# A change to a kernel

A Trainium2 kernel in raw Bass. Each change is traced through the code before it is run; then its result is given, and at the end why.

## The inputs

From the reference program:

~~~python
kernel_name = 'mk_lm_tower_d2_tok_ids512_r4_b8dcfc'
~~~

The reference program's inputs, by name, type and shape:

~~~text
x: int32 [2, 1024]
L0_tok_emb_2: float32 [25000, 128]
L0_tok_emb_3: float32 [25000, 128]
L0_tok_emb_4: float32 [25000, 128]
L0_tok_proj_w: float32 [128, 384]
L0_tok_proj_b: float32 [128]
L0_attn_W_Q: float32 [8, 128, 16]
L0_attn_W_K: float32 [8, 128, 16]
L0_attn_W_V: float32 [8, 128, 16]
L0_attn_W_G: float32 [128, 128]
L0_attn_W_O: float32 [128, 128]
L0_attn_gn_weight: float32 [128]
L0_attn_gn_bias: float32 [128]
L0_ffn_Wr: float32 [8, 128]
L0_ffn_br: float32 [8]
L0_ffn_W1: float32 [8, 128, 256]
L0_ffn_b1: float32 [8, 256]
L0_ffn_W2: float32 [8, 256, 128]
L0_ffn_b2: float32 [8, 128]
L1_attn_Wq: float32 [8, 128, 128]
L1_attn_bq: float32 [8, 128]
L1_attn_Wk: float32 [8, 128, 128]
L1_attn_bk: float32 [8, 128]
L1_attn_Wv: float32 [8, 128, 128]
L1_attn_bv: float32 [8, 128]
L1_attn_Wo: float32 [1024, 128]
L1_ffn_gamma_norm: float32 [128]
L1_ffn_Wq_w: float32 [128, 16384]
L1_ffn_Wq_b: float32 [16384]
L1_ffn_Wkv_w: float32 [128, 2048]
L1_ffn_Wkv_b: float32 [2048]
L1_ffn_aw1_w: float32 [1024, 100]
L1_ffn_aw1_b: float32 [100]
L1_ffn_aw2_w: float32 [100, 100]
L1_ffn_aw2_b: float32 [100]
L1_ffn_wz_g1: float32 [16384]
L1_ffn_wz_w1: float32 [16384, 256]
L1_ffn_wz_b1: float32 [256]
L1_ffn_wz_g2: float32 [256]
L1_ffn_wz_w2: float32 [256, 128]
L1_ffn_wz_b2: float32 [128]
~~~

## The kernel

This version passes the check below. Parts that the changes do not touch are left out, as marked.

~~~python
from contextlib import ExitStack
import numpy as np
import concourse.bass as bass
from concourse import mybir
F32 = mybir.dt.float32
F32R = mybir.dt.float32r
PARTS = ((0, 0), (0, 1), (1, 0))
BF16 = mybir.dt.bfloat16
I32 = mybir.dt.int32
U32 = mybir.dt.uint32
ALU = mybir.AluOpType
ACT = mybir.ActivationFunctionType
AX = mybir.AxisListType
P = 128
B, S, D = 2, 1024, 128
# ... lines 16 to 25 left out
NQ = -(-G * GH // QH)
# ... lines 27 to 29 left out
START = 1
# ... lines 31 to 43 left out
class Core:
# ... lines 45 to 57 left out
    def start(self):
        engines = (self.nc.sync, self.nc.gpsimd, self.nc.vector, self.nc.tensor, self.nc.scalar)
        for n, sem in enumerate(self.primed):
# ... lines 61 to 65 left out
class Norm:
    def __init__(self, core, h, ident, xT, psT, l2=False, xr=None, room=None, lift=None):
# ... lines 68 to 81 left out
        self.turned = core.sem("norm_turned")
# ... lines 83 to 85 left out
    def vector(self, e, meanwhile=None):
# ... lines 87 to 94 left out
        def sum_squares():
            for i, tiles in enumerate(halves):
# ... lines 97 to 130 left out
    def scalar(self, e):
# ... lines 132 to 141 left out
        for g in range(NT // 4):
            e.wait_ge(self.turned, START + g + 1)
# ... lines 144 to 151 left out
    def turn(self, e, g):
# ... lines 153 to 157 left out
        mm.then_inc(self.turned, 1)
# ... lines 159 to 161 left out
def embed(nc, io, keep):
    GT = 4
    with ExitStack() as ctx:
# ... lines 165 to 183 left out
        masked, turned, rows_ready, projected, h_ready = (
            m.sem(n) for n in ("masked", "turned", "rows_ready", "projected", "h_ready"))
# ... lines 186 to 204 left out
        def _(e):
# ... lines 206 to 230 left out
            for g in range(NT // GT):
                e.wait_ge(gathered[g], 16 * 3 * GT)
                for i in range(GT):
                    t, u = g * GT + i, i % 2
                    if t >= 2:
                        e.wait_ge(turned, START + t - 1)
# ... lines 237 to 242 left out
        def _(e):
            def turn(t, u):
# ... lines 245 to 248 left out
                mm.then_inc(turned, 1)
# ... lines 250 to 263 left out
        def _(e):
            for t in range(NT):
                e.wait_ge(turned, START + t + 1)
                e.wait_ge(projected, START + max(0, t - 1))
                nc.scalar.copy(rowsT[:, t % 2].rearrange("p n d -> p (n d)"), ps_t[:, t % 2, 0:3 * D]).then_inc(rows_ready, 1)
def retention(nc, io, keep):
    h, ident, xT = keep["h"], keep["ident"], keep["xT"]
    U = B * H
    K = U * TB
    LAG = 7
    with ExitStack() as ctx:
# ... lines 275 to 305 left out
        names = ("pool_chain dve_chain dist_ready proj_ready proj_used q_ready k_ready vg_ready vg_used part_made rest_made "
                 "scores_ready max_ready exped decay_ready decayed turned high_ready0 high_ready1 low_ready0 low_ready1 "
# ... lines 308 to 324 left out
        def _(e):
            for i, src in enumerate(("WQ", "WQ_rot", "WK", "WK_rot")):
# ... lines 327 to 337 left out
            for n in range(U):
# ... lines 339 to 341 left out
                for which in range(2):
                    for j, pair in enumerate(SCORE_PARTS):
# ... lines 344 to 377 left out
        def _(e):
# ... lines 379 to 405 left out
            def turn(k):
                e.wait_ge(s["decayed"], START + k + 1)
                for half in range(2):
# ... lines 409 to 411 left out
                    mm.then_inc(s["turned"], 1)
# ... lines 413 to 468 left out
        def _(e):
# ... lines 470 to 486 left out
            def exponentials(k):
                n, b, hh, i = unit(k)
                e.wait_ge(s["turned"], START + max(0, 2 * (k - 3)))
# ... lines 490 to 492 left out
            def high(k):
# ... lines 494 to 496 left out
                for half in range(2):
                    e.wait_ge(s["turned"], START + 2 * k + half + 1)
# ... lines 499 to 526 left out
        def _(e):
            c = Chain(e, s["dve_chain"])
            norm.vector(e)
            for n, (ready, tables) in enumerate((("q_ready", xpos_q_in), ("k_ready", xpos_k_in))):
# ... lines 531 to 603 left out
def experts(nc, io, keep):
    h, ident, xT = keep["h"], keep["ident"], keep["xT"]
    with ExitStack() as ctx:
# ... lines 607 to 651 left out
        def _(e):
# ... lines 653 to 680 left out
            def hidden(c, x):
# ... lines 682 to 688 left out
                for k in range(2):
                    for j, (w_part, x_part) in enumerate(PARTS):
# ... lines 691 to 784 left out
def attention(nc, io, keep):
    h, ident, xT = keep["h"], keep["ident"], keep["xT"]
    U = B * H
    K = U * TB
    LAG = 7
    SCALE = float(D) ** -0.5
    with ExitStack() as ctx:
        m = Core(nc, ctx, "mha")
        psS = m.ps("psS", [P, 2, 2, BANK])
        psT = m.ps("psT", [P, 2, BANK])
        psO = m.ps("psO", [P, 2, BANK])
        probs = m.sb("probs", [P, 4, S])
        room = probs[:].rearrange("p a s -> p (a s)")
        xr = m.sb("xr", [P, 2, NT * P], F32R)
        norm = Norm(m, h, ident, xT, psT, xr=xr, lift=1.0,
                    room=[room[:, i * NT * D:(i + 1) * NT * D].rearrange("p (t d) -> p t d", t=NT) for i in range(2)])
        probsT = m.sb("probsT", [P, 2, TB, S], F32R)
        wqT, wkT, wvT, wo = (m.sb(n, [P, H, D]) for n in ("wqT", "wkT", "wvT", "wo"))
        bq, bk, bv = (m.sb(n, [P, H]) for n in ("bq", "bk", "bv"))
        bv_wide = m.sb("bv_wide", [P, H, P])
        mean = m.sb("mean", [P, 2, H])
        wqk = m.sb("wqk", [P, 2, H * D], F32R)
        wvo = m.sb("wvo", [P, H * D])
        bvo = m.sb("bvo", [P, H * D])
        bqk = m.sb("bqk", [P, H])
        keys = m.sb("keys", [P, 2, 2, S], F32R)
        v_full = m.sb("v_full", [P, S])
        v = m.sb("v", [P, 2, 2, S], F32R)
        outT = m.sb("outT", [P, S])
        negmax = m.sb("negmax", [P, TB])
        total = m.sb("total", [P, TB])
        inv = m.sb("inv", [P, TB])
        names = ("qk_summed qk_mean q_centred k_centred bv_widened folded wqk_high wqk_ready bqk_ready wvo_ready bvo_ready "
                 "keys_made keys_high keys_ready v_made v_full_ready v_high v_ready scores_ready max_ready exped inv_ready normed "
                 "turned high_ready0 high_ready1 low_ready0 low_ready1 spent0 spent1 out_kept out_turned out_added").split()
        s = {n: m.sem(n) for n in names}
        weights_in = m.sem("weights_in")
        m.start()
        block = ctx.enter_context(nc.Block())
        head_of = lambda j: slice(j * D, (j + 1) * D)
# ... lines 825 to 830 stand in the diff
            return [(b, c) for b in range(B) for c in range(2) if step == (b + 1) * H * TB + 4 * c + 5]
        @block.sync
        def _(e):
            for dst, src in ((wqT, "Wq_heads"), (wkT, "Wk_heads"), (bq, "bq_cols"), (bk, "bk_cols"), (bv, "bv_heads"), (wvT, "Wv_heads"), (wo, "Wo")):
                e.dma_start(dst[:], io[src]).then_inc(weights_in, 16)
        @block.gpsimd
        def _(e):
            wide = lambda a: a.unsqueeze(2).to_broadcast([P, H, D])
            e.wait_ge(weights_in, 112)
            nc.gpsimd.tensor_copy(bv_wide[:], bv[:].unsqueeze(2).to_broadcast([P, H, P])).then_inc(s["bv_widened"], 1)
            e.wait_ge(s["qk_mean"], START + 2)
            nc.gpsimd.tensor_tensor(wqT[:], wqT[:], wide(mean[:, 0]), ALU.add).then_inc(s["q_centred"], 1)
            nc.gpsimd.tensor_tensor(wkT[:], wkT[:], wide(mean[:, 1]), ALU.add).then_inc(s["k_centred"], 1)
            def low_values(n, half):
                e.wait_ge(s["v_high"], START + 2 * n + half + 1)
                nc.gpsimd.tensor_tensor(v[:, n % 2, 1, chunk(half)], v_full[:, chunk(half)], v[:, n % 2, 0, chunk(half)].bitcast(F32),
                                        ALU.subtract).then_inc(s["v_ready"], 1)
            low_values(0, 0)
            low_values(0, 1)
            for step in range(K):
                e.wait_ge(s["inv_ready"], START + step + 1)
                nc.gpsimd.tensor_scalar(probs[:, step % 4], probs[:, step % 4], inv[:, step % TB:step % TB + 1], None, ALU.mult
                                        ).then_inc(s["normed"], 1)
                if step >= 1 and makes_values(step - 1):
                    low_values(*makes_values(step - 1))
        @block.tensor
        def _(e):
            def fold():
                e.wait_ge(s["q_centred"], START + 1)
                e.wait_ge(s["bv_widened"], START + 1)
                for j in range(H):
                    mm = e.matmul(psO[:, j // 4, j % 4 * D:(j % 4 + 1) * D], bv_wide[:, j], wo[:, j], start=True, stop=True)
                mm.then_inc(s["folded"], 1)
                for j in range(H):
                    mm = e.matmul(psS[:, 1, j // 4, j % 4 * D:(j % 4 + 1) * D], wvT[:, j], wo[:, j], start=True, stop=True)
                mm.then_inc(s["folded"], 1)
                e.wait_ge(s["k_centred"], START + 1)
                for j in range(H):
                    mm = e.matmul(psS[:, 0, j // 4, j % 4 * D:(j % 4 + 1) * D], wkT[:, j], wqT[:, j], start=True, stop=True)
                mm.then_inc(s["folded"], 1)
            def fold_bias():
                e.wait_ge(norm.xT_ready, START + NT // 4)
                for j in range(H):
                    mm = e.matmul(psT[:, 0, j:j + 1], wqT[:, j], bk[:, j:j + 1], start=True, stop=True)
                mm.then_inc(s["folded"], 1)
            def make_keys(n, c, dst):
                for j, (w_part, x_part) in enumerate(PARTS):
                    mm = e.matmul(dst, wqk[:, w_part, head_of(n % H)], xr[:, x_part, n // H * S + c * BANK:n // H * S + (c + 1) * BANK],
                                  start=(j == 0), stop=(j == 2))
                mm.then_inc(s["keys_made"], 1)
            def make_values(n, half, dst):
                for j in range(4):
                    t = n // H * TB + 4 * half + j
                    mm = e.matmul(dst[:, j * D:(j + 1) * D], xT[:, t * P:(t + 1) * P], wvo[:, head_of(n % H)], start=True, stop=True)
                mm.then_inc(s["v_made"], 1)
            def score(k):
                n, i = k // TB, k % TB
                if i == 0:
                    e.wait_ge(s["keys_ready"], START + 2 * n + 2)
                if k >= 2:
                    e.wait_ge(s["exped"], START + k - 1)
                for c in range(2):
                    for j, (q_part, k_part) in enumerate(PARTS):
                        mm = e.matmul(psS[:, k % 2, c, :], xr[:, q_part, n // H * S + i * P:n // H * S + (i + 1) * P],
                                      keys[:, n % 2, k_part, chunk(c)], start=(j == 0), stop=(j == 2))
# ... lines 896 to 903 stand in the diff
            def gather(step):
                n, c, q = (step - LAG) // TB, (step - LAG) % TB // 4, (step - LAG) % 4
                b, hh = n // H, n % H
                if q == 0:
                    for half in range(2):
                        e.wait_ge(s[f"low_ready{half}"], START + n * TB + 4 * c + 4)
                    e.wait_ge(s["v_ready"], START + 2 * n + 2)
                    if hh == 0 and b > 0:
                        e.wait_ge(s["out_kept"], START + 2 * (b - 1) + c + 1)
                for t in (2 * q, 2 * q + 1):
                    for v_part, p_part in PARTS:
                        mm = e.matmul(psO[:, c, :], v[:, n % 2, v_part, t * D:(t + 1) * D], probsT[:, p_part, t, chunk(c)],
                                      start=(hh == 0 and t == 0 and (v_part, p_part) == PARTS[0]),
                                      stop=(hh == H - 1 and t == TB - 1 and (v_part, p_part) == PARTS[2]), skip_group_check=True)
                if q == 3:
                    mm.then_inc(s[f"spent{c}"], 1)
            def turn_out(b, c):
                e.wait_ge(s["out_kept"], START + 2 * b + c + 1)
                for j in range(4):
                    mm = e.transpose(psT[:, 0, j * P:(j + 1) * P], outT[:, c * BANK + j * P:c * BANK + (j + 1) * P], ident[:])
                mm.then_inc(s["out_turned"], 1)
            fold()
            norm.tensor(e)
            fold_bias()
            e.wait_ge(norm.xr_ready, START + NT // 4)
            e.wait_ge(s["wqk_ready"], START + 1)
            e.wait_ge(s["wvo_ready"], START + 1)
            for c in range(2):
                make_keys(0, c, psS[:, 0, c, :])
            e.wait_ge(s["bvo_ready"], START + 1)
            for half in range(2):
                make_values(0, half, psO[:, half, :])
            e.wait_ge(s["bqk_ready"], START + 1)
            e.wait_ge(s["keys_ready"], START + 2)
            score(0)
            score(1)
# ... lines 940 to 951 stand in the diff
                    turn(step - 2)
                if step + 2 < K:
                    score(step + 2)
                if makes_keys(step):
                    n, c = makes_keys(step)
                    e.wait_ge(s["low_ready0"], START + max(0, step - 1))
                    make_keys(n, c, psT[:, 0, :])
                if makes_values(step):
                    n, half = makes_values(step)
                    e.wait_ge(s["low_ready0"], START + max(0, step - 1))
                    make_values(n, half, psT[:, 0, :])
                for b, c in adds_out(step):
                    e.wait_ge(s["low_ready0"], START + min(K, step - 1))
                    turn_out(b, c)
        @block.scalar
        def _(e):
            def high_keys(n, c, src):
                e.wait_ge(s["keys_made"], START + 2 * n + c + 1)
                e.activation(keys[:, n % 2, 0, chunk(c)], src, ACT.Identity, bias=bqk[:, n % H:n % H + 1]).then_inc(s["keys_high"], 1)
            def high_values(n, half):
                e.wait_ge(s["v_full_ready"], START + 2 * n + half + 1)
                e.copy(v[:, n % 2, 0, chunk(half)], v_full[:, chunk(half)]).then_inc(s["v_high"], 1)
            def exponentials(k):
                if k >= 4:
                    e.wait_ge(s["turned"], START + 2 * (k - 3))
                e.wait_ge(s["max_ready"], START + k + 1)
                e.activation(probs[:, k % 4], psS[:, k % 2].rearrange("p a b -> p (a b)"), ACT.Exp, bias=negmax[:, k % TB:k % TB + 1],
                             accum_out=total[:, k % TB:k % TB + 1]).then_inc(s["exped"], 1)
            def high(k):
# ... lines 981 to 988 stand in the diff
                e.wait_ge(s[f"spent{c}"], START + (b + 1) * H)
                if b > 0:
                    e.wait_ge(s["out_turned"], START + 2 * (b - 1) + c + 1)
                e.copy(outT[:, chunk(c)], psO[:, c, :]).then_inc(s["out_kept"], 1)
            norm.scalar(e)
            e.wait_ge(s["folded"], START + 3)
            e.copy(bvo[:], psO[:].rearrange("p a b -> p (a b)")).then_inc(s["bvo_ready"], 1)
            e.activation(wqk[:, 0], psS[:, 0].rearrange("p a b -> p (a b)"), ACT.Copy, scale=SCALE).then_inc(s["wqk_high"], 1)
            e.wait_ge(s["bqk_ready"], START + 1)
            for c in range(2):
                high_keys(0, c, psS[:, 0, c, :])
            for half in range(2):
                high_values(0, half)
            for step in range(K + 14):
                if step < K:
                    exponentials(step)
                for b, c in closes(step):
                    keep_out(b, c)
                if 2 <= step <= K + 1:
                    high(step - 2)
                if step >= 1 and makes_values(step - 1):
                    high_values(*makes_values(step - 1))
                if makes_keys(step):
                    high_keys(*makes_keys(step), psT[:, 0, :])
        @block.vector
        def _(e):
            def means():
                e.wait_ge(weights_in, 112)
                e.tensor_reduce(mean[:, 0], wqT[:], AX.X, ALU.add).then_inc(s["qk_summed"], 1)
                e.tensor_reduce(mean[:, 1], wkT[:], AX.X, ALU.add).then_inc(s["qk_summed"], 1)
                e.wait_ge(s["qk_summed"], START + 2)
                e.tensor_scalar(mean[:, 0], mean[:, 0], -1.0, None, ALU.mult).then_inc(s["qk_summed"], 1)
                e.wait_ge(s["qk_summed"], START + 3)
                e.tensor_tensor(mean[:, 0], mean[:, 0], bq[:], ALU.add).then_inc(s["qk_summed"], 1)
                e.wait_ge(s["qk_summed"], START + 4)
                e.tensor_scalar(mean[:, 0], mean[:, 0], 1.0 / D, None, ALU.mult).then_inc(s["qk_mean"], 1)
                e.tensor_scalar(mean[:, 1], mean[:, 1], -1.0 / D, None, ALU.mult).then_inc(s["qk_mean"], 1)
            def low_keys(n, c, src):
                e.wait_ge(s["keys_high"], START + 2 * n + c + 1)
                e.scalar_tensor_tensor(keys[:, n % 2, 1, chunk(c)], src, bqk[:, n % H:n % H + 1], keys[:, n % 2, 0, chunk(c)].bitcast(F32),
                                       ALU.add, ALU.subtract).then_inc(s["keys_ready"], 1)
            def full_values(n, half, src):
                e.wait_ge(s["v_made"], START + 2 * n + half + 1)
                if n > 0:
                    e.wait_ge(s["v_ready"], START + 2 * (n - 1) + half + 1)
                e.tensor_tensor(v_full[:, chunk(half)].rearrange("p (t d) -> p t d", t=4), src.rearrange("p (t d) -> p t d", t=4),
                                bvo[:, head_of(n % H)].unsqueeze(1).to_broadcast([P, 4, D]), ALU.add).then_inc(s["v_full_ready"], 1)
            def maxima(k):
                e.wait_ge(s["scores_ready"], START + k + 1)
                e.tensor_reduce(negmax[:, k % TB:k % TB + 1], psS[:, k % 2].rearrange("p a b -> p (a b)"), AX.X, ALU.max,
                                negate=True).then_inc(s["max_ready"], 1)
            def invert(k):
                e.wait_ge(s["exped"], START + k + 1)
                if k >= TB:
                    e.wait_ge(s["normed"], START + k - TB + 1)
# ... lines 1044 to 1050 stand in the diff
                                    ALU.subtract).then_inc(s[f"low_ready{half}"], 1)
            def add_out(b, c):
                t = b * TB + 4 * c
                e.wait_ge(s["out_turned"], START + 2 * b + c + 1)
                e.tensor_tensor(h[:, t:t + 4], psT[:, 0, :].rearrange("p (t d) -> p t d", t=4), h[:, t:t + 4], ALU.add).then_inc(s["out_added"], 1)
            norm.vector(e, means)
            e.wait_ge(s["wqk_high"], START + 1)
            e.scalar_tensor_tensor(wqk[:, 1], psS[:, 0].rearrange("p a b -> p (a b)"), SCALE, wqk[:, 0].bitcast(F32),
                                   ALU.mult, ALU.subtract).then_inc(s["wqk_ready"], 1)
            e.tensor_copy(wvo[:], psS[:, 1].rearrange("p a b -> p (a b)")).then_inc(s["wvo_ready"], 1)
            e.wait_ge(s["folded"], START + 4)
            e.tensor_scalar(bqk[:], psT[:, 0, 0:H], SCALE, None, ALU.mult).then_inc(s["bqk_ready"], 1)
            for c in range(2):
                low_keys(0, c, psS[:, 0, c, :])
            e.wait_ge(s["bvo_ready"], START + 1)
            for half in range(2):
                full_values(0, half, psO[:, half, :])
            maxima(0)
            for step in range(K + 14):
                if step + 1 < K:
                    maxima(step + 1)
                if 2 <= step <= K + 1:
                    low(step - 2)
                if step < K:
                    invert(step)
                if makes_keys(step):
                    low_keys(*makes_keys(step), psT[:, 0, :])
                if makes_values(step):
                    full_values(*makes_values(step), psT[:, 0, :])
                for b, c in adds_out(step):
                    add_out(b, c)
def latent(nc, io, keep):
    h, ident, xT = keep["h"], keep["ident"], keep["xT"]
    HL = QH * L
    NS = 2 * G * GH
    CH = 4
    with ExitStack() as ctx:
        m = Core(nc, ctx, "lat")
        ps_h = m.ps("ps_h", [P, 2, 2, BANK])
        ps_s = m.ps("ps_s", [P, 2, BANK])
        ps_t = m.ps("ps_t", [P, BANK])
# ... lines 1092 to 1123 left out
        with ExitStack() as early:
# ... lines 1125 to 1199 left out
            def _(e):
# ... lines 1201 to 1259 left out
                for g in range(G):
                    if g >= 4:
                        e.wait_ge(kv_ready, START + 2 * (g - 3))
                    for i, u in enumerate((uk, uv)):
# ... lines 1264 to 1287 left out
                for i, (first, end) in enumerate(pieces(0)):
# ... lines 1289 to 1293 left out
            def _(e):
# ... lines 1295 to 1315 left out
                for i, (first, end) in enumerate(pieces(0)):
# ... lines 1317 to 1319 left out
            def _(e):
# ... lines 1321 to 1380 left out
                for g in range(G):
                    e.wait_ge(kv_made, START + g + 1)
                    for i, (dst, ws, bias_cols) in enumerate(((kcT, wsk, bk), (vcT, wsv, bv_cols))):
# ... lines 1384 to 1403 left out
                for i, (first, end) in enumerate(pieces(0)):
# ... lines 1405 to 1408 left out
        with ExitStack() as late:
            m2 = Core(nc, late, "latm")
            K = B * NS
            LEAD = 8
# ... lines 1413 to 1417 left out
            attT = m2.sb("attT", [ROWS, 2, 2, BANK], F32R)
            sums = m2.sb("sums", [P, 2, 2, 4])
            inv = m2.sb("inv", [P, 2, 2, 4])
            newton = m2.sb("newton", [P, 2, 4])
            spread = m2.sb("spread", [P, 4, P])
            hT = m2.sb("hT", [P, 2, 2, BANK])
            th = m2.sb("th", [P, 2, BANK])
            pre = m2.sb("pre", [P, 4, D])
            tx = m2.sb("tx", [P, 4, D])
            res = m2.sb("res", [P, 2, 4, D])
            names = ("scores_ready topped shifted exped summed inv_ready weighted copied turned attT_high attT_ready z_ready squared zz_added added "
                     "h_kept g2_scaled tail_chain norm_made norm_kept norm_inverted spread_ready wide_ready h_scaled h_biased th_ready h1_ready "
                     "h1_squared power_made power_kept power_inverted res_made pre_ready tx_ready res_out").split()
            s.update({n: m2.sem(n) for n in names})
            stored = m2.sem("stored")
            rows_in = [m2.sem(f"rows{i}_in") for i in range(2)]
            m2.start()
            block = late.enter_context(nc.Block())
            FIVES = B * NQ
            group = lambda q, j: q // NQ * G + (q % NQ * QH + j) // GH
            runs = lambda q: [(j, max(i for i in range(heads_of(q)) if group(q, i) == group(q, j)) + 1) for j in range(heads_of(q))
                              if j == 0 or group(q, j) != group(q, j - 1)]
            blocks = [(q, c) for q in range(FIVES - 2) for c in range(2)] + [(q, c) for c in range(2) for q in (FIVES - 2, FIVES - 1)]
            steps = [(q, c, j) for q, c in blocks for j in range(heads_of(q))]
            first_step = lambda q, c: steps.index((q, c, 0))
            begins = [first_step(q, 0) for q in range(FIVES)] + [K]
            adds = lambda n: sum(1 for q, c, j in steps[:n] if j < QH - 1)
            KT = 4 * len(blocks)
            tile_of = lambda k: blocks[k // 4] + (k % 4,)
            heads_in = lambda k: heads_of(tile_of(k)[0])
            first_tile = lambda q, c: 4 * blocks.index((q, c))
            scored_at = []
            for k in range(KT):
                q, c, i = tile_of(k)
                behind = k >= 4 and heads_in(k - 4) < QH
                scored_at.append(first_step(q, c) - ((6, 6, 5, 4) if behind else (8, 7, 5, 4))[i])
            scored = lambda n: [k for k in range(KT) if scored_at[k] == n]
            last_scored = lambda n: max(k for k in range(KT) if scored_at[k] <= n)
            finished = lambda n: [k - 1 for k in scored(n) if k > 0] + [KT - 1] * (n == scored_at[KT - 1] + 1)
            wk_at = {min(begins[q - 1], scored_at[first_tile(q, 0)]) - 1: q for q in range(1, FIVES)}
            share_at = {}
            for q in range(1, FIVES):
                for i in range(len(pieces(q))):
                    share_at[begins[q - 1] + ((1, 3) if q == FIVES - 1 else (3, 4, 8) if full(q - 1) else (1, 2, 4))[i]] = (q, i)
            wq_at = {(begins[q - 1] - 7 if q > 1 else 1 - LEAD): q for q in range(1, FIVES)}
            vc_at = {begins[q - 1] + (1 if full(q - 1) and q < FIVES - 1 else -1): q for q in range(1, FIVES)}
            width = lambda n: ROWS if full(steps[n][0]) and steps[n][2] < QH - 1 else L
            pieces_before = lambda q: sum(len(pieces(i)) for i in range(q))
            copied_by = lambda k: sum(1 for i in range(k) if heads_in(i) == QH)
            units = [(b, c) for b in range(B) for c in range(2)]
            MIDDLE = {"norm": 0, "root": 3, "spread": 20, "wide": 30, "scale": 30, "tanh": 31, "gate": 33, "square": 34,
                      "power": 40, "power_root": 43, "result": 60, "pre": 60, "out_tanh": 60, "out": 63}
            ENDING = ({"norm": 506, "root": 506, "spread": 506, "wide": 507, "scale": 507, "tanh": 507, "gate": 508, "square": 508,
                       "power": 509, "power_root": 509, "result": 510, "pre": 511, "out_tanh": 511, "out": 511},
                      {"norm": 512, "root": 512, "spread": 512, "wide": 513, "scale": 513, "tanh": 513, "gate": 513, "square": 513,
                       "power": 514, "power_root": 514, "result": 514, "pre": 515, "out_tanh": 515, "out": 516})
            STEPS = 4
            END = K + 8
            def when(b, c, stage):
                if b == 0:
                    return NS + 2 * QH + 1 + (0 if stage in ("norm", "root") else 14 * QH * c) + MIDDLE[stage]
                return ENDING[c][stage]
            def due(n, stage):
                return [(i, b, c) for i, (b, c) in enumerate(units) if when(b, c, stage) == n]
            def rooting(n, stage):
                done = []
                for i, (b, c) in enumerate(units):
                    since = n - when(b, c, stage)
                    if b == 0 and since % QH == 0 and 0 <= since // QH < STEPS:
                        done.append((i, since // QH))
                    if b == 1:
                        done += [(i, step) for step in range(STEPS) if since == 0]
                return done
            def spare_bank(n):
                return ps_s[:, (last_scored(n) + (1 if scored(n) else 0)) % 2]
            def free_from(n):
                return n + 1 if scored(n) else n + 2
            def side(n, b, c):
                return spare_bank(n) if b == 0 else ps_s[:, c]
            def result_bank(n, b, c):
                return spare_bank(n) if b == 0 else (ps_s[:, 1], ps_z[:])[c]
            half_done = lambda b, c: max(n for n, (q, half, j) in enumerate(steps) if (q // NQ, half) == (b, c)) + 1
            def kept_in(n):
                return [c for b, c in units if n == half_done(b, c)]
            @block.sync
            def _(e):
                def load(q):
                    u = q % 2
# ... lines 1506 to 1521 left out
                for q in range(FIVES):
                    if full(q):
                        move_rows(q)
                    if q + 2 < FIVES:
# ... lines 1526 to 1533 left out
            def _(e):
# ... lines 1535 to 1537 left out
                    nc.gpsimd.tensor_tensor(wq[:], wq_in[:, q % 2], gamma_row[:].unsqueeze(1).to_broadcast([P, QH, P]),
                                            ALU.mult).then_inc(s["wq_scaled"], 1)
                def centre_wq(q):
                    e.wait_ge(s["wq_mean"], START + q + 1)
                    nc.gpsimd.tensor_tensor(wq[:], wq[:], wq_sum[:, 1].unsqueeze(2).to_broadcast([P, QH, P]),
                                            ALU.add).then_inc(s["wq_ready"], 1)
                def scale_vc(q):
                    e.wait_ge(s["share_made"], START + pieces_before(max(0, q - 1)))
                    for j, end in runs(q):
                        g = group(q, j)
                        last = nc.gpsimd.tensor_tensor(vcg[:, q % 2, j:end], vcT[:, g:g + 1, :].to_broadcast([P, end - j, L]),
                                                       g1[:, q % NQ, j:end].unsqueeze(2).to_broadcast([P, end - j, L]), ALU.mult)
                    last.then_inc(s["vcg_ready"], 1)
                def weight(k):
                    u, n = k % 3, heads_in(k)
                    e.wait_ge(s["inv_ready"], START + k + 1)
                    if k >= SLOTS:
                        e.wait_ge(s["turned"], START + first_step(*tile_of(k - 4)[:2]))
                    nc.gpsimd.tensor_tensor(
                        att[:, k % SLOTS].rearrange("p (j l) -> p j l", j=QH)[:, 0:n, 0:L], sc[:, u, 0:n * L].rearrange("p (j l) -> p j l", j=n),
                        tot[:, u, 0:n].unsqueeze(2).to_broadcast([P, n, L]), ALU.mult).then_inc(s["weighted"], 1)
                def add_squares(n):
                    b, c = n // NS, steps[n][1]
                    dst = zz[:, b, c * BANK:(c + 1) * BANK]
                    e.wait_ge(s["squared"], START + n + 1)
                    if n % NS in (0, QH):
                        nc.gpsimd.tensor_copy(dst, zsq[:, n % 2]).then_inc(s["zz_added"], 1)
                    else:
                        e.wait_ge(s["zz_added"], START + n)
                        nc.gpsimd.tensor_tensor(dst, dst, zsq[:, n % 2], ALU.add).then_inc(s["zz_added"], 1)
                def spread_norm(i, c):
                    e.wait_ge(s["norm_inverted"], START + i + 1)
                    e.wait_ge(s["wide_ready"], START + i)
                    nc.gpsimd.tensor_tensor(spread[:], ident[:].unsqueeze(1).to_broadcast([P, 4, P]),
                                            inv[:, 0, c].unsqueeze(2).to_broadcast([P, 4, P]), ALU.mult).then_inc(s["spread_ready"], 1)
                for n in range(-LEAD, END):
                    for k in finished(n):
                        weight(k)
                    if 1 <= n <= K:
                        add_squares(n - 1)
                    if n in vc_at:
# ... lines 1579 to 1586 stand in the diff
            def _(e):
                c = Chain(e, s["tail_chain"])
                def shift(k):
                    n = heads_in(k)
                    src = ps_s[:, k % 2, 0:n * L].rearrange("p (j l) -> p j l", j=n)
                    e.wait_ge(s["scores_ready"], START + k + 1)
                    e.tensor_reduce(top[:, k % 2, 0:n], src, AX.X, ALU.max).then_inc(s["topped"], 1)
                    e.wait_ge(s["topped"], START + k + 1)
                    if k >= 3:
                        e.wait_ge(s["weighted"], START + k - 2)
                        e.wait_ge(s["copied"], START + copied_by(k - 2))
                    e.tensor_tensor(sc[:, k % 3, 0:n * L].rearrange("p (j l) -> p j l", j=n), src,
                                    top[:, k % 2, 0:n].unsqueeze(2).to_broadcast([P, n, L]), ALU.subtract).then_inc(s["shifted"], 1)
                def total(k):
                    u, n = k % 3, heads_in(k)
                    e.wait_ge(s["exped"], START + k + 1)
                    e.tensor_reduce(tot[:, u, 0:n], sc[:, u, 0:n * L].rearrange("p (j l) -> p j l", j=n), AX.X, ALU.add).then_inc(s["summed"], 1)
                    e.wait_ge(s["summed"], START + k + 1)
                    e.reciprocal(tot[:, u, 0:n], tot[:, u, 0:n]).then_inc(s["inv_ready"], 1)
                def low(n):
                    w = width(n)
                    e.wait_ge(s["attT_high"], START + n + 1)
                    e.tensor_tensor(attT[0:w, n % 2, 1], ps_t[0:w, :], attT[0:w, n % 2, 0].bitcast(F32), ALU.subtract).then_inc(s["attT_ready"], 1)
                def mean_wq(q):
                    e.wait_ge(s["wq_scaled"], START + q + 1)
                    e.tensor_reduce(wq_sum[:, 0], wq[:], AX.X, ALU.add).then_inc(s["wq_summed"], 1)
                    e.wait_ge(s["wq_summed"], START + q + 1)
                    e.scalar_tensor_tensor(wq_sum[:, 1], wq_sum[:, 0], -1.0 / D, bq[:, q % NQ, :],
                                           ALU.mult, ALU.add).then_inc(s["wq_mean"], 1)
                def low_wk(q, bank):
                    e.wait_ge(s["wk_high"], START + q + 1)
                    cols = slice(0, heads_of(q) * L)
                    e.tensor_tensor(wk[:, q % 2, 1, cols], bank[:, cols], wk[:, q % 2, 0, cols].bitcast(F32), ALU.subtract).then_inc(s["wk_ready"], 1)
                def low_share(q, i, bank):
                    j, end = pieces(q)[i]
                    cols = slice(j * FF2, end * FF2)
                    e.wait_ge(s["share_high"], START + pieces_before(q) + i + 1)
                    e.tensor_tensor(share[0:L, q % 2, 1, cols], bank[0:L, 0:(end - j) * FF2], share[0:L, q % 2, 0, cols].bitcast(F32),
                                    ALU.subtract).then_inc(s["share_ready"], 1)
                def inverse_root(which, halves, step, floor, done):
                    x, y, tmp = sums[:, which, halves], inv[:, which, halves], newton[:, halves]
# ... lines 1628 to 1665 left out
                        last = e.tensor_scalar(hT[:, half, f], hT[:, half, f], b1[:, f:f + 1], None, ALU.add)
                    last.then_inc(s["h_biased"], 1)
                def gate(i, half):
                    e.wait_ge(s["th_ready"], START + i + 1)
                    e.scalar_tensor_tensor(hT[:, half], th[:], 1.0, hT[:, half], ALU.add, ALU.mult).then_inc(s["h1_ready"], 1)
                def project(i, half, bank):
                    e.wait_ge(s["res_made"], START + i + 1)
                    e.wait_ge(s["power_inverted"], START + i + 1)
                    e.wait_ge(s["res_out"], START + i)
                    for t in range(4):
                        last = e.scalar_tensor_tensor(pre[:, t], bank[:, t * D:(t + 1) * D], inv[:, 1, half, t:t + 1], b2[:], ALU.mult, ALU.add)
                    last.then_inc(s["pre_ready"], 1)
                def finish(i, b, half):
                    e.wait_ge(s["tx_ready"], START + i + 1)
                    if i >= 2:
                        e.wait_ge(stored, 16 * 2)
                    c.then(e.scalar_tensor_tensor(pre[:], tx[:], 1.0, pre[:], ALU.add, ALU.mult))
                    e.scalar_tensor_tensor(res[:, half], pre[:], 0.5, h[:, b * TB + 4 * half:b * TB + 4 * half + 4], ALU.mult, ALU.add
                                           ).then_inc(s["res_out"], 1)
                for n in range(-LEAD, END):
                    for k in scored(n)[:-1]:
                        shift(k)
                        total(k - 1)
                    for k in scored(n)[-1:]:
                        shift(k)
                    if n in wk_at:
                        low_wk(wk_at[n], spare_bank(n))
                    if n in share_at:
                        low_share(*share_at[n], spare_bank(n))
                    for i, b, half in due(n, "norm"):
                        if b == 0:
                            keep_norm(i, half, side(n, b, half)[:, 4 * half:])
                    for i, b, half in due(n, "power"):
                        if b == 0:
                            keep_power(i, half, side(n, b, half))
                    for i, b, half in due(n, "scale"):
                        if b == 0:
                            scale_h(i, half, side(n, b, half))
                    for i, b, half in due(n, "pre"):
                        project(i, half, result_bank(n, b, half))
                    for k in finished(n)[-1:]:
# ... lines 1707 to 1714 stand in the diff
                        if b == 1:
                            keep_norm(i, half, side(n, b, half))
                    for i, step in rooting(n, "root"):
                        root_of_norm(i, *units[i], step)
                    for i, b, half in due(n, "scale"):
                        if b == 1:
                            scale_h(i, half, side(n, b, half))
                    for i, b, half in due(n, "gate"):
                        gate(i, half)
                    for i, b, half in due(n, "power"):
                        if b == 1:
                            keep_power(i, half, side(n, b, half))
                    for i, step in rooting(n, "power_root"):
                        root_of_power(i, units[i][1], step)
                    for i, b, half in due(n, "out"):
                        finish(i, b, half)
            @block.scalar
            def _(e):
                def exponentials(k):
                    cols = slice(0, heads_in(k) * L)
                    e.wait_ge(s["shifted"], START + k + 1)
                    e.activation(sc[:, k % 3, cols], sc[:, k % 3, cols], ACT.Exp).then_inc(s["exped"], 1)
                def copy_last(k):
                    if heads_in(k) < QH:
                        return
                    e.wait_ge(s["inv_ready"], START + k + 1)
                    if k >= SLOTS:
                        e.wait_ge(s["turned"], START + first_step(*tile_of(k - 4)[:2]))
                    e.activation(att[:, k % SLOTS].rearrange("p (j l) -> p j l", j=QH)[:, 0:QH - 1, L:ROWS],
                                 sc[:, k % 3, (QH - 1) * L:HL].rearrange("p (j l) -> p j l", j=QH - 1),
                                 ACT.Copy, scale=tot[:, k % 3, QH - 1:QH]).then_inc(s["copied"], 1)
                def high(n):
                    w = width(n)
                    e.wait_ge(s["turned"], START + n + 1)
                    if n >= 2:
                        e.wait_ge(s["z_ready"], START + n - 1)
                    e.copy(attT[0:w, n % 2, 0], ps_t[0:w, :]).then_inc(s["attT_high"], 1)
                def square(n):
                    e.wait_ge(s["z_ready"], START + n + 1)
                    if n >= 2:
# ... lines 1755 to 1762 left out
                def high_share(q, i, bank):
                    j, end = pieces(q)[i]
                    e.wait_ge(s["share_made"], START + pieces_before(q) + i + 1)
                    if q >= 2:
                        e.wait_ge(s["added"], START + adds(begins[q - 1]))
# ... lines 1768 to 1784 left out
                for n in range(-LEAD, END):
# ... lines 1786 to 1809 left out
            def _(e):
# ... lines 1811 to 1825 left out
                def score(k):
# ... lines 1827 to 1832 left out
                    for i, (x_part, w_part) in enumerate(PARTS):
# ... lines 1834 to 1850 left out
                def turn(n):
# ... lines 1852 to 1859 left out
                    mm.then_inc(s["turned"], 1)
# ... lines 1861 to 1881 left out
                def reduce_heads(n):
# ... lines 1883 to 1885 left out
                    for i, (v_part, a_part) in enumerate(PARTS):
# ... lines 1887 to 1922 left out
                for n in range(-LEAD, END):
                    for made in (n - 2, n - 1):
                        if made >= -LEAD and free_from(made) == n:
# ... lines 1926 to 1954 left out
def layout(inputs):
# ... lines 1956 to 1962 left out
    for n, (first, last) in enumerate(((1, 0), (1, 1), (2, 1))):
# ... lines 1964 to 2031 left out
~~~

## The check

Each version is built for the chip and then run in the instruction-level simulator with its race detector on. The run must end, and the outputs must be finite and agree with the reference within bounds. A version can fail by a data race, a semaphore race, a deadlock, NaN or inf, wrong values, a read of memory that it has not written, or a refusal by the build. The simulator fills memory that was never written with NaN and refuses most reads of bytes that still belong to an earlier tile.

## Change 1, to the kernel above

~~~diff
--- before.py
+++ after.py
@@ -825,6 +825,7 @@
         chunk = lambda c: slice(c * BANK, (c + 1) * BANK)
         makes_keys = lambda step: (step // TB + 1, step % TB // 2 - 1) if step < K - TB and step % TB in (2, 4) else None
         makes_values = lambda step: ((step + 2) // TB, (step + 2) % TB // 2) if TB <= step + 2 < K and (step + 2) % TB in (0, 2) else None
+        halves_of = lambda k: (1, 0) if makes_keys(k + 1) or makes_values(k + 1) else (0, 1)
         def closes(step):
             return [(b, c) for b in range(B) for c in range(2) if step == (b + 1) * H * TB + 4 * c + 3]
         def adds_out(step):
@@ -896,8 +897,14 @@
                 mm.then_inc(s["scores_ready"], 1)
             def turn(k):
                 e.wait_ge(s["normed"], START + k + 1)
-                for half in range(2):
+                for half in halves_of(k):
                     e.wait_ge(s[f"low_ready{half}"], START + k)
+                    if half == 0 and makes_keys(k + 1):
+                        n, c = makes_keys(k + 1)
+                        e.wait_ge(s["keys_ready"], START + 2 * n + c + 1)
+                    if half == 0 and makes_values(k + 1):
+                        n, i = makes_values(k + 1)
+                        e.wait_ge(s["v_full_ready"], START + 2 * n + i + 1)
                     for j in range(4):
                         mm = e.transpose(psT[:, half, j * P:(j + 1) * P], probs[:, k % 4, (4 * half + j) * P:(4 * half + j + 1) * P], ident[:])
                     mm.then_inc(s["turned"], 1)
@@ -940,12 +947,6 @@
             for step in range(K + 14):
                 if LAG <= step < K + LAG:
                     gather(step)
-                if step >= 1 and makes_keys(step - 1):
-                    n, c = makes_keys(step - 1)
-                    e.wait_ge(s["keys_ready"], START + 2 * n + c + 1)
-                if step >= 1 and makes_values(step - 1):
-                    n, half = makes_values(step - 1)
-                    e.wait_ge(s["v_full_ready"], START + 2 * n + half + 1)
                 for b, c in adds_out(step - 1):
                     e.wait_ge(s["out_added"], START + 2 * b + c + 1)
                 if 2 <= step <= K + 1:
@@ -981,8 +982,8 @@
                 n, i = k // TB, k % TB
                 if i % 4 == 0 and n > 0:
                     e.wait_ge(s[f"spent{i // 4}"], START + n)
-                for half in range(2):
-                    e.wait_ge(s["turned"], START + 2 * k + half + 1)
+                for nth, half in enumerate(halves_of(k)):
+                    e.wait_ge(s["turned"], START + 2 * k + nth + 1)
                     e.copy(probsT[:, 0, 4 * half:4 * half + 4, i * P:(i + 1) * P], psT[:, half, :].rearrange("p (j s) -> p j s", j=4)
                            ).then_inc(s[f"high_ready{half}"], 1)
             def keep_out(b, c):
@@ -1044,7 +1045,7 @@
                 e.reciprocal(inv[:, k % TB:k % TB + 1], total[:, k % TB:k % TB + 1]).then_inc(s["inv_ready"], 1)
             def low(k):
                 i = k % TB
-                for half in range(2):
+                for half in halves_of(k):
                     high, rest = (probsT[:, part, 4 * half:4 * half + 4, i * P:(i + 1) * P] for part in range(2))
                     e.wait_ge(s[f"high_ready{half}"], START + k + 1)
                     e.tensor_tensor(rest, psT[:, half, :].rearrange("p (j s) -> p j s", j=4), high.bitcast(F32),
@@ -1579,8 +1580,8 @@
                         scale_vc(vc_at[n])
                     if n in wq_at:
                         scale_wq(wq_at[n])
-                    if n - 2 in wq_at:
-                        centre_wq(wq_at[n - 2])
+                    if n - 3 in wq_at:
+                        centre_wq(wq_at[n - 3])
                     for i, b, c in due(n, "spread"):
                         spread_norm(i, c)
             @block.vector
@@ -1707,8 +1708,8 @@
                         total(k)
                     if 0 <= n + 1 < K:
                         low(n + 1)
-                    if n - 1 in wq_at:
-                        mean_wq(wq_at[n - 1])
+                    if n - 2 in wq_at:
+                        mean_wq(wq_at[n - 2])
                     if n == -LEAD:
                         e.tensor_tensor(w2[:], w2[:], g2[:].unsqueeze(2).to_broadcast([P, 2, D]), ALU.mult).then_inc(s["g2_scaled"], 1)
                     for i, b, half in due(n, "norm"):
~~~

### Trace

1. The hunks, in order.
- Attention helpers: new `halves_of(k)`, giving (1, 0) when `makes_keys(k + 1)` or `makes_values(k + 1)` holds.
- Tensor `turn(k)`: half order from `halves_of`; the `keys_ready` / `v_full_ready` waits now sit in front of half 0 (psT bank 0).
- Tensor loop: the same two waits leave the top of the step.
- Scalar `high(k)`: same order, with `turned` counted by `nth`.
- Vector `low(k)`: same order.
- Latent gpsimd loop: `centre_wq` goes from `n - 2 in wq_at` to `n - 3` (wq, `wq_mean`, `wq_ready`).
- Latent vector loop: `mean_wq` goes from `n - 1 in wq_at` to `n - 2` (wq_sum, `wq_scaled`, `wq_mean`).

2. `halves_of` indices, TB = S/P = 8. `makes_keys` holds at step%8 in (2, 4), `makes_values` at step%8 in (6, 0). `turn(k)` runs at step k+2, so k+1 is step-1, the same index the removed waits used. First trip k=0: `makes_keys(1)` and `makes_values(1)` are None, so (0, 1). Middle k=9: `makes_keys(10)` = (2, 0), so (1, 0). Last k=K-1: `makes_keys(K)` fails `step < K - TB` and `makes_values(K)` fails `step + 2 < K`. Every step at which a removed wait fired lies inside `2 <= step <= K + 1`, so none is lost.

3. Can half 1 of `turn` overwrite anything? Keys and values go to `psT[:, 0, :]`; half 1 is the other bank. Its old reader is `low(k-1)`, closed by `e.wait_ge(s[f"low_ready{half}"], START + k)`. For half 0 the new wait comes before the transposes. At k=9 it is `keys_ready` START+5, which `low_keys(2, 0)` supplies after its `keys_high` wait, so scalar and vector are both done with bank 0. For values, `v_full_ready` marks the only PSUM reader.

4. Does `turned` still name the right half? Tensor, `high` and `low` all follow `halves_of(k)`. For k=9, START+19 means half 1 and START+20 half 0, and `high` waits 2*9+0+1 and 2*9+1+1. The Trainium skill states that MATMULs complete in program order, so the count follows issue. `exponentials(13)` waits START+20, both halves of turn 9. `make_keys` waits `low_ready0` START+step-1, a count per half that the order leaves alone.

5. Could the attention order block? At tensor step 11, half 0 waits for `low_keys` of step 10. Vector reaches it after `maxima(11)`, `low(8)` and `invert(10)`; scalar reaches `high_keys` after `high(8)`. None of these needs turn 9, and `score(12)` was issued before the keys. `turn_out` falls at step%8 of 5 or 1, with `out_added` still waited at the next step's top. This half of the change holds.

6. Latent: the chain for one q is `scale_wq` -> `mean_wq` -> `centre_wq` -> `wq_ready` -> wk matmul -> `wk_high` -> `low_wk(q)` on vector at `wk_at[q]`. The tensor lines that read wq and the scalar lines giving `wk_high` are left out. What is printed is that `centre_wq` writes the final wq and is the shown source of `wq_ready`, and `low_wk` waits `wk_high` START+q+1.

7. Numbers for the schedule. QH's definition is left out, but the name `FIVES` and the constants fit QH=5: `ENDING` puts unit (1, 0) at 506 and (1, 1) at 512, with stages to 516 inside END=K+8. That gives K=512, NS=256, G*GH=128, NQ=26 (25 fives and a three), FIVES=52. The tail blocks are (50,0) at 496, (51,0) at 501, (50,1) at 504 and (51,1) at 509. So begins[50]=496, begins[51]=501, and half 0 ends at 504, consistent with 506.

8. First q: `wq_at` has -7 for q=1, mean now at -5, centre at -4, `wk_at[1]` = min(0, 2)-1 = -1. Slack remains. Middle q=10: begins[9]=90, wq at 83, mean 85, centre 86, wk at 89. Slack remains. For q=26: begins[25]=250, first tile behind a short block at 256-6=250, wk at 249, centre at 246. Fine.

9. Last q=51: its first tile is scored at 501-8=493, because the tile four back belongs to (50,0), a full block. `wk_at[51]` = min(496, 493)-1 = 492. `wq_at` has 496-7=489. Mean is now at 491 and centre at 492; before, 490 and 491. So centre lands in the same iteration as `low_wk(51)`. Does order inside iteration 492 permit that?

10. Tiles of (50,0), behind full block (49,1), are scored at 496 minus (8, 7, 5, 4) = 488, 489, 491, 492. So `scored(492)` = [k], the fourth tile, and `finished(492)` = [k-1].
- Gpsimd at 492: `for k in finished(n): weight(k)` comes first, and it waits `inv_ready` for tile k-1. `centre_wq(51)` is later in the same body.
- Vector at 492: `scored(n)[:-1]` is empty, so there is no early `total`. Then `shift(k)`, then `low_wk(51)`, and only afterwards `for k in finished(n)[-1:]` with `total(k-1)`, which raises that `inv_ready`.

11. The cycle: `weight(k-1)` waits for `total(k-1)`; that stands behind `low_wk(51)` on vector's in-order queue; `low_wk(51)` waits for `wk_high` of q=51; that needs the wk product of the centred wq; the centring stands behind `weight(k-1)` on gpsimd. Could `total(k-1)` have been issued at 491? `finished(491)` holds the tile scored at 489, i.e. k-2, so no. With the old offset, centring at 491 preceded this weight and the cycle was open.

12. Does `mean_wq` at 491 add a block? `scale_wq` at 489 precedes it and it sits at the end of the vector body, so it closes. Only the centring is late.

13. Weighing: the attention reorder is sound; its riskiest access, half 0 of `turn` over the key bank, is ordered by the moved `keys_ready` wait. The latent delay closes a wait cycle at step 492 on every schedule, provided the unseen wk matmul waits for `wq_ready`, its evident purpose. The forecast is a deadlock among gpsimd, vector, scalar and tensor near the end of the latent phase, before any output comparison.

Verdict before the run: it deadlocks (chance of passing: 6 in 100).

### Result

The version deadlocked.

~~~text
DeadlockException: Deadlock detected!
simulate(): machine quiescent with 42 timeline(s) still parked — deadlock:
  core 0 I-14778: parked on SemWait { wait: SyncWait { sync_type: semaphore, id: 159, ant_name: Some("latm_res_out"), wait_mode: sem_ge_imm, wait_value: Some(4), wait_reg: None }, receive_overhead_ns: 0 }
  core 0 I-17823: parked on SemWait { wait: SyncWait { sync_type: semaphore, id: 130, ant_name: Some("latm_inv_ready"), wait_mode: sem_ge_imm, wait_value: Some(404), wait_reg: None }, receive_overhead_ns: 8 }
  core 0 I-23686: parked on SemWait { wait: SyncWait { sync_type: semaphore, id: 111, ant_name: Some("lat_wk_high"), wait_mode: sem_ge_imm, wait_value: Some(53), wait_reg: None }, receive_overhead_ns: 7 }
  core 0 I-29565: parked on SemWait { wait: SyncWait { sync_type: semaphore, id: 110, ant_name: Some("lat_wk_made"), wait_mode: sem_ge_imm, wait_value: Some(53), wait_reg: None }, receive_overhead_ns: 4 }
  core 0 I-41071: parked on SemWait { wait: SyncWait { sync_type: semaphore, id: 116, ant_name: Some("lat_wq_ready"), wait_mode: sem_ge_imm, wait_value: Some(53), wait_reg: None }, receive_overhead_ns: 29 }
[cut]
~~~

## Why change 1 failed

Another version passed the same check. Against the failing version:

~~~diff
--- before.py
+++ after.py
@@ -1460,7 +1460,7 @@
             for q in range(1, FIVES):
                 for i in range(len(pieces(q))):
                     share_at[begins[q - 1] + ((1, 3) if q == FIVES - 1 else (3, 4, 8) if full(q - 1) else (1, 2, 4))[i]] = (q, i)
-            wq_at = {(begins[q - 1] - 7 if q > 1 else 1 - LEAD): q for q in range(1, FIVES)}
+            wq_at = {(begins[q - 1] - (9 if q == FIVES - 1 else 7) if q > 1 else 1 - LEAD): q for q in range(1, FIVES)}
             vc_at = {begins[q - 1] + (1 if full(q - 1) and q < FIVES - 1 else -1): q for q in range(1, FIVES)}
             width = lambda n: ROWS if full(steps[n][0]) and steps[n][2] < QH - 1 else L
             pieces_before = lambda q: sum(len(pieces(i)) for i in range(q))
~~~

The fault is a circular wait around iteration 492 of the latent loops. `wk_at` holds 492 for q=51, from min(496, 493)-1, and `wq_at` holds 489, so `if n - 3 in wq_at:` moves `centre_wq(51)` from 491 to 492. There GpSimd first runs `weight(402)`, which waits for `latm_inv_ready` at 404 (START+402+1). `total(402)` would raise it, but Vector issues `low_wk(51)` earlier in the same iteration, and that waits for `lat_wk_high` at 53. The parked waits on `lat_wk_high`, `lat_wk_made` and `lat_wq_ready`, all at 53 = START+51+1, close the ring back to `centre_wq(51)`. The message names no engines, so matching each instruction to its queue is likely rather than shown.

The earlier offset centred at 491, behind `weight(401)`, whose `total(401)` Vector issues at 491, before `low_wk(51)`. The repair's `(9 if q == FIVES - 1 else 7)` puts scaling at 487, mean at 489 and centring at 490. This cures the ring; no check is silenced.

The deciding rule comes from the code's issue order plus the Trainium skill's statement that ScalarE, VectorE and GpSimdE queues are strict FIFO. A chip would hang too (not run).

The trace in hindsight. The forecast was right. Steps 9 to 11 decided it, by finding that centring and `low_wk(51)` share iteration 492 while `total(402)` stands behind the latter. Step 12 misplaces `mean_wq`: it stands after `low(n + 1)`, with several loops below it, not at the end of the vector body; those loops have nothing to do at 491, so its conclusion stands. Steps 6, 8 and 9 write `wk_at[q]`, though `wk_at` maps an iteration to q; their numbers are right. Step 7 inferred QH=5 from the name `FIVES` and the constants, and steps 6, 11 and 13 assumed that the unseen wk matmul waits for `wq_ready`. The message settles both as far as needed: 404 is tile 402, the third of (50,0), and 53 is q=51, with `lat_wq_ready` parked. The repaired version, which keeps the attention reorder, passed, which agrees with steps 2 to 5.

To carry over. When a producer stage is delayed by one iteration in loops replayed on several in-order queues, recompute its distance to the consumer for the irregular last item, and check which waits precede each within the shared iteration.
